# A change to a kernel

A Trainium2 kernel in raw Bass. Each change is traced through the code before it is run; then its result is given, and at the end why.

## The inputs

From the reference program:

~~~python
kernel_name = 'mk_cond_resid_d2_seqx_r2_10ffca'
_drawn_inputs = setup_inputs
def setup_inputs(seed: int=0):
    np.random.seed(seed)
    _w = jnp.asarray
    def _rec_inputs():
        import jax
        import jax.numpy as jnp
        _rk = jax.random.key(seed)
        x = -7.109e-05 + 0.9999 * jax.random.normal(jax.random.fold_in(_rk, 1), (8, 1024, 512), jnp.float32)
        _lenS = 1024 - jax.random.randint(jax.random.fold_in(_rk, 7), (8,), 0, max(1, 1024 // 4) + 1, jnp.int32)
        _lenS2 = 1024 - jax.random.randint(jax.random.fold_in(_rk, 8), (8,), 0, max(1, 1024 // 4) + 1, jnp.int32)
        cond_1024 = -0.00356592 + 0.997978 * jax.random.normal(jax.random.fold_in(_rk, 11), (8, 512), jnp.float32)
        return (x, cond_1024)
    x, cond_1024 = _rec_inputs()
    def _L0_cond_setup():
        import jax, jax.numpy as jnp
        import numpy as np
        import math
        N, T, D, H = (128, 256, 512, 512)
        key = jax.random.key(seed)
        k1, k2, k3, k4 = jax.random.split(key, 4)
        x = jax.random.normal(k1, (N, T, D), dtype=jnp.float32)
        h0 = jax.random.normal(k2, (N, H), dtype=jnp.float32)
        Wx = jax.random.normal(k3, (D, H), dtype=jnp.float32) / math.sqrt(D)
        Wh = jax.random.normal(k4, (H, H), dtype=jnp.float32) / math.sqrt(H)
        b = jnp.zeros((H,), dtype=jnp.float32)
        return {'x': x, 'h0': h0, 'Wx': Wx, 'Wh': Wh, 'b': b}
    _L0_cond_all = _L0_cond_setup()
    _L0_cond_in = {k: v for k, v in _L0_cond_all.items() if k in ('Wx', 'Wh', 'b')}
    del _L0_cond_all
    def _L1_cond_setup():
        import jax, jax.numpy as jnp
        import numpy as np
        N, T, D, H = (128, 256, 512, 512)
        key = jax.random.key(seed)
        k1, k2, k3, k4 = jax.random.split(key, 4)
        x = jax.random.normal(k1, (N, T, D), dtype=jnp.float32)
        h0 = jax.random.normal(k2, (N, H), dtype=jnp.float32)
        Wx = jax.random.normal(k3, (D, H), dtype=jnp.float32) / np.sqrt(D)
        Wh = jax.random.normal(k4, (H, H), dtype=jnp.float32) / np.sqrt(H)
        b = jnp.zeros((H,), dtype=jnp.float32)
        return {'x': x, 'h0': h0, 'Wx': Wx, 'Wh': Wh, 'b': b}
    _L1_cond_all = _L1_cond_setup()
    _L1_cond_in = {k: v for k, v in _L1_cond_all.items() if k in ('Wx', 'Wh', 'b')}
    del _L1_cond_all
    return {'x': x, 'cond_1024': cond_1024, 'L0_cond_Wx': _L0_cond_in['Wx'], 'L0_cond_Wh': _L0_cond_in['Wh'], 'L0_cond_b': _L0_cond_in['b'], 'L1_cond_Wx': _L1_cond_in['Wx'], 'L1_cond_Wh': _L1_cond_in['Wh'], 'L1_cond_b': _L1_cond_in['b']}
def setup_inputs(seed=0):
    import zlib
    import numpy as np
    out = dict(_drawn_inputs(seed))
    spreads = {'L0_cond_b': (0.0, 0.1), 'L1_cond_b': (0.0, 0.1)}
    factors = {}
    for name, (base, spread) in spreads.items():
        noise = np.random.default_rng([zlib.crc32(name.encode()), seed]).standard_normal(out[name].shape)
        drawn = base * np.exp(spread * noise) if base else spread * noise
        out[name] = jnp.asarray(drawn.astype(out[name].dtype))
    for name, factor in factors.items():
        out[name] = (out[name] * factor).astype(out[name].dtype)
    return out
~~~

## The kernel

This version passes the check below.

~~~python
from contextlib import ExitStack
import numpy as np
import concourse.bass as bass
from concourse import mybir
F32 = mybir.dt.float32
BF16 = mybir.dt.bfloat16
ALU = mybir.AluOpType
ACT = mybir.ActivationFunctionType
P = 128
B, T, D = 8, 1024, 512
KC = D // P
QG = 4
S4 = 4
ROWS = S4 * B
COLS = KC * B
GRP = S4 * COLS
NG = T // S4
DMA = 16
RING = 8
HALF = 4 * (P + B)
LAG = RING
WARM = 8
FIRST = 2
AFTER = T // RING - 1
END = AFTER + 3
LAYERS = (0, 1)
def number(l, s):
    n = s - LAG * l
    return n if 0 <= n < T else None
ORDER = [(l, n) for s in range(T + LAG) for l in LAYERS if (n := number(l, s)) is not None]
STEP_AT = {step: i + 1 for i, step in enumerate(ORDER)}
PROJECT = ({0: (1, 3), 1: (0, 0)}, {0: (0, 1), 1: (0, 2)}, {0: (0, 3), 1: (1, 0)}, {0: (1, 1), 1: (1, 2)})
def build(nc, x, h_init, weights, out):
    ctx = ExitStack()
    with ctx:
        def sb(name, shape, dt=F32):
            return ctx.enter_context(nc.sbuf_tensor(name, shape, dt))
        def sem(name):
            return ctx.enter_context(nc.semaphore(name))
        wx = [sb(f"wx{l}", [P, KC, D]) for l in LAYERS]
        wh = [sb(f"wh{l}", [P, KC, D]) for l in LAYERS]
        bias = [sb(f"bias{l}", [P, P]) for l in LAYERS]
        zeros = sb("zeros", [P, P], BF16)
        h_first = sb("h_first", [P, COLS])
        h = [sb(f"h{l}", [P, 2 * HALF + B]) for l in LAYERS]
        zt = [[sb(f"zt{l}_{i}", [P, P]) for i in range(2)] for l in LAYERS]
        x_pe, x_dve, x_mid, x_out = ([sb(f"{name}{j}", [P, GRP]) for j in range(2)]
                                     for name in ("x_pe", "x_dve", "x_mid", "x_out"))
        ps = [[ctx.enter_context(nc.psum_tensor(f"ps{l}_{i}", [P, 512], F32)) for i in range(2)] for l in LAYERS]
        s_wx0 = [sem(f"wx0_loaded{k}") for k in range(KC)]
        s_wx1 = sem("wx1_loaded")
        s_wh = [sem(f"wh_loaded{l}") for l in LAYERS]
        s_bias = sem("bias_loaded")
        s_zeros = sem("zeros_made")
        s_marked = sem("banks_marked")
        s_clear = sem("cleared")
        s_first = sem("h_first_loaded")
        s_hinit = sem("h_first_placed")
        x_first = [sem(f"x_first{j}") for j in range(2)]
        seeded = sem("seeded")
        rec_done = sem("rec_done")
        zt_done = sem("zt_done")
        x_used = sem("x_pe_used")
        mid_done = sem("mid_done")
        out_done = sem("out_done")
        h_last = sem("h_last")
        x_pe_loaded = [sem(f"x_pe_loaded{j}") for j in range(2)]
        x_dve_loaded = [sem(f"x_dve_loaded{j}") for j in range(2)]
        out_free = [sem(f"out_free{j}") for j in range(2)]
        h_done = [sem(f"h_done{j}") for j in range(2)]
        def h_count(l, n):
            s = n + LAG * l
            steps = [(m, t) for t in range(s - s % S4, s + 1) for m in LAYERS
                     if number(m, t) is not None and (m, number(m, t)) != (0, T - 1)]
            return h_done[s // S4 % 2], steps.index((l, s)) + 1
        block = ctx.enter_context(nc.Block())
        def window(n):
            w = n % RING
            return w // 4 * HALF + w % 4 * P + (32 if w % 4 == 3 else 0), B * ((n + 1) % 4)
        def h_of(l, n):
            at, off = window(n)
            return h[l][:, at:at + P].rearrange("p (k r) -> p k r", r=ROWS)[:, :, off:off + B]
        def h_group(l, c):
            at = c % 2 * HALF + B
            return h[l][:, at:at + HALF].rearrange("p (s z) -> p s z", s=S4)[:, :, 0:P].rearrange(
                "p s (k r) -> p s k r", r=ROWS)[:, :, :, 0:B]
        def x_group(xs, c):
            return xs[c % 2][:, :].rearrange("p (k s b) -> p s k b", s=S4, b=B)
        @block.sync
        def _(sp):
            def load(xs, loaded, c):
                sp.dma_start(xs[c % 2][:, :], x[:, c, :]).then_inc(loaded[c % 2], DMA)
            sp.dma_start(x_pe[0][:, :], x[:, 0, :]).then_inc(x_first[0], DMA)
            for k in range(KC):
                sp.dma_start(wx[0][:, k, :], weights[0][0][:, k, :]).then_inc(s_wx0[k], DMA)
            sp.dma_start(x_pe[1][:, :], x[:, 1, :]).then_inc(x_first[1], DMA)
            load(x_dve, x_dve_loaded, 0)
            load(x_dve, x_dve_loaded, 1)
            sp.wait_ge(s_wh[0], DMA)
            sp.dma_start(wx[1][:, :, :], weights[1][0]).then_inc(s_wx1, DMA)
            sp.dma_start(wh[1][:, :, :], weights[1][1]).then_inc(s_wh[1], DMA)
            for c in range(1, NG + 4):
                if c >= 4:
                    sp.wait_ge(out_done, c - 3)
                    sp.dma_start(out[:, c - 4, :], x_out[c % 2][:, :]).then_inc(out_free[c % 2], DMA)
                if 2 <= c < NG:
                    sp.wait_ge(mid_done, c - 1)
                    load(x_dve, x_dve_loaded, c)
                if 2 <= c + 1 < NG:
                    sp.wait_ge(x_used, c)
                    load(x_pe, x_pe_loaded, c + 1)
            for e in out_free:
                sp.wait_ge(e, NG // 2 * DMA)
        @block.tensor
        def _(pe):
            def bank(l, c, g):
                return ps[l][c % 2][32 * g:32 * g + 32, 0:P]
            def project(l, c, k):
                src = (x_mid if l else x_pe)[c % 2][:, k * ROWS:(k + 1) * ROWS]
                for g in range(QG):
                    mm = pe.matmul(bank(l, c, g), src, wx[l][:, k, g * P:(g + 1) * P], start=False, stop=False,
                                   skip_group_check=True, tile_position=(0, 32 * g))
                if l == 0 and k == KC - 1:
                    mm.then_inc(x_used, 1)
            def recur(l, n):
                at, _ = window(n - 1)
                if n:
                    pe.wait_ge(*h_count(l, n - 1))
                for k in range(KC):
                    for g in range(QG):
                        mm = pe.matmul(bank(l, n // S4, g), h[l][:, at + k * ROWS:at + (k + 1) * ROWS],
                                       wh[l][:, k, g * P:(g + 1) * P], start=False, stop=k == KC - 1,
                                       skip_group_check=True, tile_position=(0, 32 * g))
                mm.then_inc(rec_done, 1)
            def projection(s, half):
                l, k = PROJECT[s % S4][half]
                c = (s - 6) // S4 if l else s // S4 + 1
                if 0 <= c < NG:
                    if k == 0 and (l, c) == (0, 1):
                        pe.wait_ge(x_first[1], DMA)
                    if k == 0 and l == 0 and c in (2, 3):
                        pe.wait_ge(seeded, c + 3)
                    if k == 0 and (l, c) == (1, 0):
                        pe.wait_ge(s_wx1, DMA)
                    if k == 0 and (l, c) == (1, NG - 1):
                        pe.wait_ge(mid_done, NG)
                    project(l, c, k)
            def turn(r):
                for s in range(RING * r, RING * (r + 1)):
                    if (n := number(0, s)) is not None:
                        recur(0, n)
                    projection(s, 0)
                    if (n := number(1, s)) is not None:
                        if n == 0:
                            pe.wait_ge(s_wh[1], DMA)
                        recur(1, n)
                    projection(s, 1)
            pe.wait_ge(s_zeros, 1)
            for i in range(WARM):
                for l in LAYERS:
                    for c in range(2):
                        for g in range(QG):
                            mm = pe.matmul(bank(l, c, g), zeros[:, 0:ROWS], zeros[:, :], start=True, stop=False,
                                           skip_group_check=True, tile_position=(0, 32 * g))
            mm.then_inc(s_marked, 1)
            pe.wait_ge(x_first[0], DMA)
            pe.wait_ge(seeded, 1)
            for k in range(KC):
                pe.wait_ge(s_wx0[k], DMA)
                project(0, 0, k)
            pe.wait_ge(s_wh[0], DMA)
            pe.wait_ge(s_hinit, 2)
            pe.wait_ge(seeded, 4)
            for r in range(FIRST):
                turn(r)
            with pe.Fori(0, AFTER - FIRST, 1):
                turn(FIRST)
            for r in range(AFTER, END):
                turn(r)
        @block.scalar
        def _(act):
            def seed(l, c):
                return act.activation(ps[l][c % 2][:, 0:P], bias[l][:, :], ACT.Copy)
            def tanh(l, n):
                if l == 0:
                    c = (n + 5) // S4
                    if n % S4 == 3 and 2 <= c < NG:
                        act.wait_ge(x_pe_loaded[c % 2], DMA * (c // 2))
                    c = (n - 5) // S4
                    if n % S4 == 1 and c >= 0:
                        act.wait_ge(mid_done, c + 1)
                act.wait_ge(zt_done, STEP_AT[l, n])
                src = zt[l][n % 2][:, :].rearrange("p (k r) -> p k r", r=ROWS)
                off = B * (n % S4)
                act.activation(h_of(l, n), src[:, :, off:off + B], ACT.Tanh).then_inc(
                    h_last if n == T - 1 else h_count(l, n)[0], 1)
                c = n // S4 + 2
                if n % S4 == S4 - 1 and c < NG:
                    op = seed(l, c)
                    if l == 0 and c < 4:
                        op.then_inc(seeded, 1)
            def slot(s):
                last = None
                for l in LAYERS:
                    if (n := number(l, s)) is not None:
                        tanh(l, n)
                    if (m := number(l, s - 1)) is not None:
                        last = (l, m)
                if s % S4 == 0 and s:
                    done, count = h_count(*last)
                    act.sem_inc(done, -count)
            for l in LAYERS:
                act.dma_start(bias[l][:, :], weights[l][2]).then_inc(s_bias, DMA)
            act.dma_start(wh[0][:, :, :], weights[0][1]).then_inc(s_wh[0], DMA)
            act.wait_ge(s_marked, 1)
            act.wait_ge(s_bias, 2 * DMA)
            for l, c in ((0, 0), (0, 1), (1, 0), (1, 1)):
                seed(l, c).then_inc(seeded, 1)
            for s in range(T + LAG):
                slot(s)
        @block.gpsimd
        def _(pool):
            pool.dma_start(h_first[:, :], h_init).then_inc(s_first, DMA)
            for l in LAYERS:
                pool.memset(h[l][:, :], 0.0).then_inc(s_clear, 1)
        @block.vector
        def _(dve):
            def turn(l, n):
                dve.wait_ge(rec_done, STEP_AT[l, n])
                dve.transpose(zt[l][n % 2][:, :], ps[l][n // S4 % 2][:, 0:P]).then_inc(zt_done, 1)
            def sum_mid(c):
                dve.wait_ge(x_dve_loaded[c % 2], DMA * (c // 2 + 1))
                if c >= 2:
                    dve.wait_ge(out_done, c - 1)
                dve.tensor_tensor(x_group(x_mid, c), x_group(x_dve, c), h_group(0, c), ALU.add).then_inc(mid_done, 1)
            def sum_out(c):
                if c >= 2:
                    dve.wait_ge(out_free[c % 2], DMA * (c // 2))
                dve.tensor_tensor(x_group(x_out, c), x_group(x_mid, c), h_group(1, c), ALU.add).then_inc(out_done, 1)
            def slot(s):
                for l in LAYERS:
                    if (n := number(l, s)) is not None:
                        turn(l, n)
                if s % S4 == 0:
                    for l, total in ((1, sum_out), (0, sum_mid)):
                        n = s - LAG * l
                        if n == T:
                            dve.wait_ge(h_last, l + 1)
                        if 0 < n <= T:
                            total(n // S4 - 1)
            dve.memset(zeros[:, :], 0.0).then_inc(s_zeros, 1)
            dve.wait_ge(s_clear, 2)
            dve.wait_ge(s_first, DMA)
            for l in LAYERS:
                dve.tensor_copy(h_of(l, -1), h_first[:, :].rearrange("p (k b) -> p k b", k=KC)).then_inc(s_hinit, 1)
            for s in range(T + LAG + 1):
                slot(s)
def kernel(x, cond_1024, L0_cond_Wx, L0_cond_Wh, L0_cond_b, L1_cond_Wx, L1_cond_Wh, L1_cond_b):
    import concourse.bacc as bacc
    from concourse.bass_utils import run_bass_kernel_spmd
    packed = np.ascontiguousarray
    x, cond = np.asarray(x), np.asarray(cond_1024)
    arrays = {
        "x_t": packed(x.reshape(B, T // S4, S4, QG, KC, 32).transpose(3, 5, 1, 4, 2, 0).reshape(P, T // S4, GRP)),
        "cond_t": packed(cond.reshape(B, QG, KC, 32).transpose(1, 3, 2, 0).reshape(P, COLS)),
    }
    for l, (wx, wh, b) in enumerate(((L0_cond_Wx, L0_cond_Wh, L0_cond_b), (L1_cond_Wx, L1_cond_Wh, L1_cond_b))):
        for name, w in (("wx", wx), ("wh", wh)):
            arrays[f"{name}{l}_in"] = packed(
                np.asarray(w).reshape(QG, KC, 32, D).transpose(0, 2, 1, 3).reshape(P, KC, D))
        arrays[f"b{l}_in"] = packed(np.repeat(np.asarray(b).reshape(QG, P), 32, axis=0))
    nc = bacc.Bacc("TRN2", target_bir_lowering=False, num_devices=1)
    ap = {n: nc.dram_tensor(n, a.shape, mybir.dt.from_np(a.dtype), kind="ExternalInput").ap()
          for n, a in arrays.items()}
    out = nc.dram_tensor("out_t", (P, T // S4, GRP), F32, kind="ExternalOutput").ap()
    build(nc, ap["x_t"], ap["cond_t"], [(ap[f"wx{l}_in"], ap[f"wh{l}_in"], ap[f"b{l}_in"]) for l in (0, 1)], out)
    r = run_bass_kernel_spmd(nc, [arrays], core_ids=[0])
    got = np.asarray(r.results[0]["out_t"])
    return np.ascontiguousarray(
        got.reshape(QG, 32, T // S4, KC, S4, B).transpose(5, 2, 4, 0, 3, 1).reshape(B, T, D))
~~~

## The check

Each version is built for the chip and then run in the instruction-level simulator with its race detector on. The run must end, and the outputs must be finite and agree with the reference within bounds. A version can fail by a data race, a semaphore race, a deadlock, NaN or inf, wrong values, a read of memory that it has not written, or a refusal by the build. The simulator fills memory that was never written with NaN and refuses most reads of bytes that still belong to an earlier tile. The race detector takes semaphore waits and drains, with what follows from them, as order. Queue order serves between TensorE's matmuls and transposes, except in the row-tile case below; on another engine it does not order a compute instruction's write after an earlier compute instruction's read, whatever the distance. It also counts as data races, when nothing orders them, two engines on one PSUM bank and 32-partition quadrant, reads included; two matmuls from different row tiles of one tiling mode into one bank and quadrant; and two Pool instructions in which different Q7 cores both read or both write the same 16 partitions, the cores being counted from each operand's start partition. A wait on an engine's compute instruction covers its earlier compute instructions. Most reads of SBUF or PSUM bytes last written under another tensor's name are refused, padding included.

## Change 1, to the kernel above

~~~diff
--- before.py
+++ after.py
@@ -6,9 +6,12 @@
 BF16 = mybir.dt.bfloat16
 ALU = mybir.AluOpType
 ACT = mybir.ActivationFunctionType
+AX = mybir.AxisListType
 P = 128
 B, T, D = 8, 1024, 512
 KC = D // P
+KB = 2
+PARTS = 3
 QG = 4
 S4 = 4
 ROWS = S4 * B
@@ -29,37 +32,64 @@
     return n if 0 <= n < T else None
 ORDER = [(l, n) for s in range(T + LAG) for l in LAYERS if (n := number(l, s)) is not None]
 STEP_AT = {step: i + 1 for i, step in enumerate(ORDER)}
-PROJECT = ({0: (1, 3), 1: (0, 0)}, {0: (0, 1), 1: (0, 2)}, {0: (0, 3), 1: (1, 0)}, {0: (1, 1), 1: (1, 2)})
+PROJECT = (((0, 0), (0, 1)), ((0, 2), (1, 0)), ((1, 1), (1, 2)), ((1, 3), (0, 3)))
+BLOCKS = ((0, 1, 2), (1, 0, 2), (2, 1, 3), (3, 1, 2))
+LOWEST = (0, 0, 1, 1)
 def build(nc, x, h_init, weights, out):
     ctx = ExitStack()
     with ctx:
         def sb(name, shape, dt=F32):
             return ctx.enter_context(nc.sbuf_tensor(name, shape, dt))
+        def psum(name):
+            return ctx.enter_context(nc.psum_tensor(name, [P, 512], F32))
         def sem(name):
             return ctx.enter_context(nc.semaphore(name))
+        def upper(ap):
+            return ap.bitcast(BF16).rearrange("p (n two) -> p n two", two=2)[:, :, 1]
         wx = [sb(f"wx{l}", [P, KC, D]) for l in LAYERS]
         wh = [sb(f"wh{l}", [P, KC, D]) for l in LAYERS]
         bias = [sb(f"bias{l}", [P, P]) for l in LAYERS]
+        wh_rest = sb("wh_rest", [P, KB * D])
+        wh_part = sb("wh_part", [P, PARTS, KB * D], BF16)
         zeros = sb("zeros", [P, P], BF16)
+        ones = sb("ones", [P, P])
+        mask = sb("mask", [P, P])
         h_first = sb("h_first", [P, COLS])
-        h = [sb(f"h{l}", [P, 2 * HALF + B]) for l in LAYERS]
+        h0 = sb("h0", [P, 2 * HALF + B])
+        h1 = sb("h1", [P, RING * P])
+        z1 = [sb(f"z1_{i}", [P, COLS]) for i in range(2)]
         zt = [[sb(f"zt{l}_{i}", [P, P]) for i in range(2)] for l in LAYERS]
         x_pe, x_dve, x_mid, x_out = ([sb(f"{name}{j}", [P, GRP]) for j in range(2)]
                                      for name in ("x_pe", "x_dve", "x_mid", "x_out"))
-        ps = [[ctx.enter_context(nc.psum_tensor(f"ps{l}_{i}", [P, 512], F32)) for i in range(2)] for l in LAYERS]
+        ps0 = [psum(f"ps0_{i}") for i in range(2)]
+        ps_xw1 = [psum(f"ps_xw1_{i}") for i in range(2)]
+        ps_rec1 = [psum(f"ps_rec1_{i}") for i in range(2)]
         s_wx0 = [sem(f"wx0_loaded{k}") for k in range(KC)]
         s_wx1 = sem("wx1_loaded")
         s_wh = [sem(f"wh_loaded{l}") for l in LAYERS]
+        s_wrest = sem("wh_rest_made")
+        s_wpart = sem("wh_part_made")
         s_bias = sem("bias_loaded")
         s_zeros = sem("zeros_made")
+        s_ones = sem("ones_made")
+        s_mask = sem("mask_made")
         s_marked = sem("banks_marked")
         s_clear = sem("cleared")
         s_first = sem("h_first_loaded")
         s_hinit = sem("h_first_placed")
+        s_hrest = sem("h_first_rest")
+        s_hsplit = sem("h_first_split")
         x_first = [sem(f"x_first{j}") for j in range(2)]
-        seeded = sem("seeded")
+        s_seed = sem("first_banks_seeded")
+        seed0_done = sem("seed0_done")
+        seed1_done = sem("seed1_done")
+        proj1_done = sem("proj1_done")
+        zt1_done = sem("zt1_done")
+        z1_done = sem("z1_done")
+        rest_done = sem("rest_done")
+        split_done = sem("split_done")
         rec_done = sem("rec_done")
-        zt_done = sem("zt_done")
+        zt0_done = sem("zt0_done")
         x_used = sem("x_pe_used")
         mid_done = sem("mid_done")
         out_done = sem("out_done")
@@ -77,13 +107,23 @@
         def window(n):
             w = n % RING
             return w // 4 * HALF + w % 4 * P + (32 if w % 4 == 3 else 0), B * ((n + 1) % 4)
-        def h_of(l, n):
+        def h0_of(n):
             at, off = window(n)
-            return h[l][:, at:at + P].rearrange("p (k r) -> p k r", r=ROWS)[:, :, off:off + B]
-        def h_group(l, c):
+            return h0[:, at:at + P].rearrange("p (k r) -> p k r", r=ROWS)[:, :, off:off + B]
+        def h0_group(c):
             at = c % 2 * HALF + B
-            return h[l][:, at:at + HALF].rearrange("p (s z) -> p s z", s=S4)[:, :, 0:P].rearrange(
+            return h0[:, at:at + HALF].rearrange("p (s z) -> p s z", s=S4)[:, :, 0:P].rearrange(
                 "p s (k r) -> p s k r", r=ROWS)[:, :, :, 0:B]
+        def h1_step(n):
+            return h1[:, n % RING * P:(n % RING + 1) * P].rearrange("p (k r) -> p k r", r=ROWS)
+        def h1_bits(n):
+            return h1[:, n % RING * P:(n % RING + 1) * P].bitcast(BF16).rearrange(
+                "p (k r two) -> p k r two", r=ROWS, two=2)[:, :, :, 1]
+        def h1_cols(n, part):
+            at = BLOCKS[(n + 1) % S4][part] * B
+            return slice(at, at + B)
+        def h1_of(n):
+            return h1_step(n)[:, :, h1_cols(n, 0)]
         def x_group(xs, c):
             return xs[c % 2][:, :].rearrange("p (k s b) -> p s k b", s=S4, b=B)
         @block.sync
@@ -97,8 +137,8 @@
             load(x_dve, x_dve_loaded, 0)
             load(x_dve, x_dve_loaded, 1)
             sp.wait_ge(s_wh[0], DMA)
+            sp.dma_start(wh[1][:, :, :], weights[1][1]).then_inc(s_wh[1], DMA)
             sp.dma_start(wx[1][:, :, :], weights[1][0]).then_inc(s_wx1, DMA)
-            sp.dma_start(wh[1][:, :, :], weights[1][1]).then_inc(s_wh[1], DMA)
             for c in range(1, NG + 4):
                 if c >= 4:
                     sp.wait_ge(out_done, c - 3)
@@ -113,99 +153,143 @@
                 sp.wait_ge(e, NG // 2 * DMA)
         @block.tensor
         def _(pe):
-            def bank(l, c, g):
-                return ps[l][c % 2][32 * g:32 * g + 32, 0:P]
+            split_base = seed_base = 0
+            def rows(bank, g):
+                return bank[32 * g:32 * g + 32, 0:P]
             def project(l, c, k):
                 src = (x_mid if l else x_pe)[c % 2][:, k * ROWS:(k + 1) * ROWS]
+                bank = (ps_xw1 if l else ps0)[c % 2]
                 for g in range(QG):
-                    mm = pe.matmul(bank(l, c, g), src, wx[l][:, k, g * P:(g + 1) * P], start=False, stop=False,
+                    mm = pe.matmul(rows(bank, g), src, wx[l][:, k, g * P:(g + 1) * P], start=False, stop=False,
                                    skip_group_check=True, tile_position=(0, 32 * g))
-                if l == 0 and k == KC - 1:
-                    mm.then_inc(x_used, 1)
-            def recur(l, n):
+                if k == KC - 1:
+                    mm.then_inc(proj1_done if l else x_used, 1)
+            def recur0(n):
                 at, _ = window(n - 1)
                 if n:
-                    pe.wait_ge(*h_count(l, n - 1))
+                    pe.wait_ge(*h_count(0, n - 1))
                 for k in range(KC):
                     for g in range(QG):
-                        mm = pe.matmul(bank(l, n // S4, g), h[l][:, at + k * ROWS:at + (k + 1) * ROWS],
-                                       wh[l][:, k, g * P:(g + 1) * P], start=False, stop=k == KC - 1,
+                        mm = pe.matmul(rows(ps0[n // S4 % 2], g), h0[:, at + k * ROWS:at + (k + 1) * ROWS],
+                                       wh[0][:, k, g * P:(g + 1) * P], start=False, stop=k == KC - 1,
                                        skip_group_check=True, tile_position=(0, 32 * g))
+                mm.then_inc(rec_done, 1)
+            def recur1(n):
+                bank = ps_rec1[n % 2]
+                if n:
+                    pe.wait_ge(*h_count(1, n - 1))
+                else:
+                    pe.wait_ge(s_wh[1], DMA)
+                    pe.wait_ge(seed1_done, 1)
+                for k in range(KB, KC):
+                    for g in range(QG):
+                        pe.matmul(rows(bank, g), h1_step(n - 1)[:, k, :], wh[1][:, k, g * P:(g + 1) * P],
+                                  start=False, stop=False, skip_group_check=True, tile_position=(0, 32 * g))
+                if n:
+                    pe.wait_ge(split_done, n - split_base)
+                else:
+                    pe.wait_ge(s_hsplit, 1)
+                    pe.wait_ge(s_wpart, PARTS)
+                for k in range(KB):
+                    for i in range(PARTS):
+                        for g in range(QG):
+                            at = k * D + g * P
+                            mm = pe.matmul(rows(bank, g), h1_bits(n - 1)[:, k, :], wh_part[:, i, at:at + P],
+                                           start=False, stop=k == KB - 1 and i == PARTS - 1, skip_group_check=True,
+                                           tile_position=(0, 32 * g))
                 mm.then_inc(rec_done, 1)
             def projection(s, half):
                 l, k = PROJECT[s % S4][half]
-                c = (s - 6) // S4 if l else s // S4 + 1
+                c = (s - 5) // S4 if l else s // S4 + 1
                 if 0 <= c < NG:
                     if k == 0 and (l, c) == (0, 1):
                         pe.wait_ge(x_first[1], DMA)
-                    if k == 0 and l == 0 and c in (2, 3):
-                        pe.wait_ge(seeded, c + 3)
+                    if k == 0 and l == 0 and c >= 2:
+                        pe.wait_ge(seed0_done, c - 1 - seed_base)
                     if k == 0 and (l, c) == (1, 0):
                         pe.wait_ge(s_wx1, DMA)
-                    if k == 0 and (l, c) == (1, NG - 1):
-                        pe.wait_ge(mid_done, NG)
+                        pe.wait_ge(mid_done, 1)
                     project(l, c, k)
             def turn(r):
                 for s in range(RING * r, RING * (r + 1)):
                     if (n := number(0, s)) is not None:
-                        recur(0, n)
+                        recur0(n)
                     projection(s, 0)
                     if (n := number(1, s)) is not None:
-                        if n == 0:
-                            pe.wait_ge(s_wh[1], DMA)
-                        recur(1, n)
+                        recur1(n)
                     projection(s, 1)
+            def taken(r):
+                return RING * r - 1 - LAG, 2 * r - 1
             pe.wait_ge(s_zeros, 1)
             for i in range(WARM):
-                for l in LAYERS:
-                    for c in range(2):
-                        for g in range(QG):
-                            mm = pe.matmul(bank(l, c, g), zeros[:, 0:ROWS], zeros[:, :], start=True, stop=False,
-                                           skip_group_check=True, tile_position=(0, 32 * g))
+                for bank in (*ps0, *ps_xw1, *ps_rec1):
+                    for g in range(QG):
+                        mm = pe.matmul(rows(bank, g), zeros[:, 0:ROWS], zeros[:, :], start=True, stop=False,
+                                       skip_group_check=True, tile_position=(0, 32 * g))
             mm.then_inc(s_marked, 1)
             pe.wait_ge(x_first[0], DMA)
-            pe.wait_ge(seeded, 1)
+            pe.wait_ge(s_seed, 1)
             for k in range(KC):
                 pe.wait_ge(s_wx0[k], DMA)
                 project(0, 0, k)
             pe.wait_ge(s_wh[0], DMA)
             pe.wait_ge(s_hinit, 2)
-            pe.wait_ge(seeded, 4)
+            pe.wait_ge(s_seed, 4)
             for r in range(FIRST):
                 turn(r)
+            split_base, seed_base = taken(FIRST)
+            pe.sem_inc(split_done, -split_base)
+            pe.sem_inc(seed0_done, -seed_base)
             with pe.Fori(0, AFTER - FIRST, 1):
                 turn(FIRST)
+                pe.sem_inc(split_done, taken(FIRST)[0] - taken(FIRST + 1)[0])
+                pe.sem_inc(seed0_done, taken(FIRST)[1] - taken(FIRST + 1)[1])
+            split_base, seed_base = taken(AFTER)
             for r in range(AFTER, END):
                 turn(r)
         @block.scalar
         def _(act):
             def seed(l, c):
-                return act.activation(ps[l][c % 2][:, 0:P], bias[l][:, :], ACT.Copy)
-            def tanh(l, n):
-                if l == 0:
-                    c = (n + 5) // S4
-                    if n % S4 == 3 and 2 <= c < NG:
-                        act.wait_ge(x_pe_loaded[c % 2], DMA * (c // 2))
-                    c = (n - 5) // S4
-                    if n % S4 == 1 and c >= 0:
-                        act.wait_ge(mid_done, c + 1)
-                act.wait_ge(zt_done, STEP_AT[l, n])
-                src = zt[l][n % 2][:, :].rearrange("p (k r) -> p k r", r=ROWS)
+                return act.activation((ps_xw1 if l else ps0)[c % 2][:, 0:P], bias[l][:, :], ACT.Copy)
+            def begin1(n):
+                c, t = n // S4, n % S4
+                if t == 0:
+                    act.wait_ge(proj1_done, c + 1)
+                act.activation(ps_rec1[n % 2][:, 0:P], ps_xw1[c % 2][:, 0:P], ACT.Copy,
+                               scale=mask[:, 32 * t:32 * t + 1]).then_inc(seed1_done, 1)
+            def tanh0(n):
+                c = (n + 5) // S4
+                if n % S4 == 3 and 2 <= c < NG:
+                    act.wait_ge(x_pe_loaded[c % 2], DMA * (c // 2))
+                act.wait_ge(zt0_done, n + 1)
+                src = zt[0][n % 2][:, :].rearrange("p (k r) -> p k r", r=ROWS)
                 off = B * (n % S4)
-                act.activation(h_of(l, n), src[:, :, off:off + B], ACT.Tanh).then_inc(
-                    h_last if n == T - 1 else h_count(l, n)[0], 1)
-                c = n // S4 + 2
-                if n % S4 == S4 - 1 and c < NG:
-                    op = seed(l, c)
-                    if l == 0 and c < 4:
-                        op.then_inc(seeded, 1)
+                act.activation(h0_of(n), src[:, :, off:off + B], ACT.Tanh).then_inc(
+                    h_last if n == T - 1 else h_count(0, n)[0], 1)
+            def tanh1(n):
+                if n % S4 == 0:
+                    act.wait_ge(mid_done, n // S4 + 2)
+                act.wait_ge(z1_done, n + 1)
+                act.activation(h1_of(n), z1[n % 2][:, :].rearrange("p (k b) -> p k b", k=KC), ACT.Tanh).then_inc(
+                    h_count(1, n)[0], 1)
             def slot(s):
                 last = None
                 for l in LAYERS:
-                    if (n := number(l, s)) is not None:
-                        tanh(l, n)
-                    if (m := number(l, s - 1)) is not None:
+                    if (m := number(l, s - 1)) is not None and (l, m) != (0, T - 1):
                         last = (l, m)
+                if (n := number(0, s)) is not None:
+                    tanh0(n)
+                    c = n // S4 + 2
+                    if n % S4 == S4 - 1 and c < NG:
+                        seed(0, c).then_inc(seed0_done, 1)
+                if (n := number(1, s + 1)) is not None:
+                    begin1(n)
+                c = s // S4 - 1
+                if s % S4 == 0 and 2 <= c < NG:
+                    act.wait_ge(seed1_done, S4 * (c - 1))
+                    seed(1, c)
+                if (n := number(1, s)) is not None:
+                    tanh1(n)
                 if s % S4 == 0 and s:
                     done, count = h_count(*last)
                     act.sem_inc(done, -count)
@@ -215,44 +299,89 @@
             act.wait_ge(s_marked, 1)
             act.wait_ge(s_bias, 2 * DMA)
             for l, c in ((0, 0), (0, 1), (1, 0), (1, 1)):
-                seed(l, c).then_inc(seeded, 1)
+                seed(l, c).then_inc(s_seed, 1)
+            act.wait_ge(s_mask, 1)
             for s in range(T + LAG):
                 slot(s)
         @block.gpsimd
         def _(pool):
             pool.dma_start(h_first[:, :], h_init).then_inc(s_first, DMA)
-            for l in LAYERS:
-                pool.memset(h[l][:, :], 0.0).then_inc(s_clear, 1)
+            pool.memset(h0[:, :], 0.0).then_inc(s_clear, 1)
+            pool.memset(h1[:, :], 0.0).then_inc(s_clear, 1)
+            pool.wait_ge(s_wh[1], DMA)
+            full, rest = wh[1][:, 0:KB, :].rearrange("p k d -> p (k d)"), wh_rest[:, :]
+            pool.tensor_tensor(rest, full, upper(full), ALU.subtract).then_inc(s_wrest, 1)
+            pool.tensor_copy(wh_part[:, 0, :], upper(full)).then_inc(s_wpart, 1)
+            pool.wait_ge(s_wrest, 1)
+            pool.tensor_copy(wh_part[:, 1, :], upper(rest)).then_inc(s_wpart, 1)
+            pool.tensor_tensor(wh_part[:, 2, :], rest, upper(rest), ALU.subtract).then_inc(s_wpart, 1)
         @block.vector
         def _(dve):
-            def turn(l, n):
-                dve.wait_ge(rec_done, STEP_AT[l, n])
-                dve.transpose(zt[l][n % 2][:, :], ps[l][n // S4 % 2][:, 0:P]).then_inc(zt_done, 1)
+            def turn0(n):
+                dve.wait_ge(rec_done, STEP_AT[0, n])
+                dve.transpose(zt[0][n % 2][:, :], ps0[n // S4 % 2][:, 0:P]).then_inc(zt0_done, 1)
+            def turn1(n):
+                dve.wait_ge(rec_done, STEP_AT[1, n])
+                dve.transpose(zt[1][n % 2][:, :], ps_rec1[n % 2][:, 0:P]).then_inc(zt1_done, 1)
+            def total1(n):
+                at = LOWEST[n % S4] * B
+                dve.wait_ge(zt1_done, n + 1)
+                dve.tensor_reduce(z1[n % 2][:, :].rearrange("p (k b) -> p k b", k=KC),
+                                  zt[1][n % 2][:, :].rearrange("p (k r) -> p k r", r=ROWS)[
+                                      :, :, at:at + PARTS * B].rearrange("p k (i b) -> p k b i", b=B),
+                                  AX.X, ALU.add).then_inc(z1_done, 1)
+            def rest(n, part):
+                step, to, of = h1_step(n), h1_cols(n, part), h1_cols(n, part - 1)
+                return dve.tensor_tensor(step[:, 0:KB, to], step[:, 0:KB, of], h1_bits(n)[:, 0:KB, of], ALU.subtract)
+            def split1(n):
+                dve.wait_ge(*h_count(1, n))
+                rest(n, 1).then_inc(rest_done, 1)
+                dve.wait_ge(rest_done, n + 1)
+                rest(n, 2).then_inc(split_done, 1)
             def sum_mid(c):
                 dve.wait_ge(x_dve_loaded[c % 2], DMA * (c // 2 + 1))
                 if c >= 2:
                     dve.wait_ge(out_done, c - 1)
-                dve.tensor_tensor(x_group(x_mid, c), x_group(x_dve, c), h_group(0, c), ALU.add).then_inc(mid_done, 1)
+                if c == NG - 1:
+                    dve.wait_ge(h_last, 1)
+                dve.tensor_tensor(x_group(x_mid, c), x_group(x_dve, c), h0_group(c), ALU.add).then_inc(mid_done, 1)
             def sum_out(c):
                 if c >= 2:
                     dve.wait_ge(out_free[c % 2], DMA * (c // 2))
-                dve.tensor_tensor(x_group(x_out, c), x_group(x_mid, c), h_group(1, c), ALU.add).then_inc(out_done, 1)
+                for t in range(S4):
+                    n = S4 * c + t
+                    dst = x_out[c % 2][:, :].rearrange("p (k s b) -> p k s b", s=S4, b=B)[:, :, t, :]
+                    src = x_mid[c % 2][:, :].rearrange("p (k s b) -> p k s b", s=S4, b=B)[:, :, t, :]
+                    op = dve.tensor_tensor(dst, src, h1_of(n), ALU.add)
+                op.then_inc(out_done, 1)
             def slot(s):
-                for l in LAYERS:
-                    if (n := number(l, s)) is not None:
-                        turn(l, n)
+                if (n := number(0, s)) is not None:
+                    turn0(n)
                 if s % S4 == 0:
-                    for l, total in ((1, sum_out), (0, sum_mid)):
-                        n = s - LAG * l
-                        if n == T:
-                            dve.wait_ge(h_last, l + 1)
-                        if 0 < n <= T:
-                            total(n // S4 - 1)
+                    if 0 <= (c := s // S4 - 3) < NG:
+                        sum_out(c)
+                    if 0 <= (c := s // S4 - 1) < NG:
+                        sum_mid(c)
+                if (n := number(1, s)) is not None:
+                    turn1(n)
+                    total1(n)
+                    split1(n)
             dve.memset(zeros[:, :], 0.0).then_inc(s_zeros, 1)
+            dve.memset(ones[:, :], 0.0).then_inc(s_ones, 1)
+            dve.wait_ge(s_ones, 1)
+            for t in range(S4):
+                at = (ROWS + B) * t
+                dve.memset(ones[:, at:at + B], 1.0).then_inc(s_ones, 1)
+            dve.wait_ge(s_ones, 1 + S4)
+            dve.transpose(mask[:, :], ones[:, :]).then_inc(s_mask, 1)
             dve.wait_ge(s_clear, 2)
             dve.wait_ge(s_first, DMA)
-            for l in LAYERS:
-                dve.tensor_copy(h_of(l, -1), h_first[:, :].rearrange("p (k b) -> p k b", k=KC)).then_inc(s_hinit, 1)
+            for dst in (h0_of(-1), h1_of(-1)):
+                dve.tensor_copy(dst, h_first[:, :].rearrange("p (k b) -> p k b", k=KC)).then_inc(s_hinit, 1)
+            dve.wait_ge(s_hinit, 2)
+            rest(-1, 1).then_inc(s_hrest, 1)
+            dve.wait_ge(s_hrest, 1)
+            rest(-1, 2).then_inc(s_hsplit, 1)
             for s in range(T + LAG + 1):
                 slot(s)
 def kernel(x, cond_1024, L0_cond_Wx, L0_cond_Wh, L0_cond_b, L1_cond_Wx, L1_cond_Wh, L1_cond_b):
~~~

### Trace

1. Hunks in order.
 - Constants: `KB`, `PARTS`, `BLOCKS`, `LOWEST` and a new `PROJECT` order.
 - Allocations: `wh_rest`, `wh_part`, `ones`, `mask` and `z1` are new. `h` becomes `h0` and `h1`. The PSUM banks become `ps0`, `ps_xw1` and `ps_rec1`. Many semaphores are added.
 - Views: `h1_step`, `h1_bits`, `h1_cols`, `h1_of`.
 - SP: `wh[1]` is loaded before `wx[1]`.
 - TensorE: `recur0`, `recur1`, new projection waits, and decrements of `split_done` and `seed0_done`.
 - ScalarE: `begin1`, `tanh0`, `tanh1`, a new slot order. The `mid_done` wait moves from layer 0 to layer 1.
 - Pool: three bf16 parts of `wh[1]`.
 - VectorE: `turn0`, `turn1`, `total1`, `split1`, the mask, new guards on the sums.

2. Are there enough banks, and are the accumulate bits set? Six [P, 512] fp32 tensors take six of the eight banks. The warm loop runs over `(*ps0, *ps_xw1, *ps_rec1)` with `start=True` on columns 0:P of every quadrant, so the bits are left set. The Trainium skill's PSUM page says ScalarE writes do not alter them, so a later `start=False` matmul adds onto the seed.

3. Does the split arithmetic close? For step n, t = n%4. `BLOCKS[t][0]` is t, and the block sets are {0,1,2}, {1,0,2}, {2,1,3}, {3,1,2}. `LOWEST` starts the three-block sums at 0, 0, 1, 1, which covers each set. For k >= 2 the other blocks hold the zeros of Pool's memset, because slot n%8 always has the same t. The mask: `ones` has columns 40t to 40t+7 set, and the 32x32 block transpose makes `mask[p, 32t]` equal 1 for p%32 in 8t to 8t+7. So the projected sum enters only block t's rows. The upper halves of h, its rest and the second rest, times three parts of the weight, add up close to fp32.

4. Are the new operands legal and written first? Pool works in SBUF only, waits for `s_wh[1]`, and waits for `s_wrest` before reading `wh_rest`. `recur1(0)` waits for `s_hsplit` and `s_wpart` at 3 before the split matmuls. The fp32 matmuls before these read k = 2, 3 of `h1`, placed under `s_hinit` at 2. PSUM writes stay fp32.

5. Projection of layer 1: c = (s-5)//4. For c = 0 the k order is 0 at s=5, 1 and 2 at s=6, 3 at s=7. The k=0 part waits for `mid_done` 1, met by `sum_mid(0)` in VectorE slot 4. For c = 2, s=13 follows `recur1(5)`, which waits for `tanh1(4)` in ScalarE slot 12, and `seed(1, 2)` precedes that in the same slot. So the seed comes before the projection. At c >= 1 `recur1` at slot 4c+5 waits for `split_done`, which follows `sum_mid(c)` on VectorE.

6. Can `begin1` meet TensorE in a bank? `begin1(n)` writes `ps_rec1[n % 2]` in slot n+7. The previous user n-2 was transposed before `tanh1(n-2)` passed its `z1_done` wait in slot n+6. It reads `ps_xw1` after `proj1_done` c+1, and the next writes there go to the other bank. The reseed waits for `seed1_done` 4(c-1), so all reads of c-2 are over. No conflict follows.

7. `h_done` decrements: VectorE now waits on these counts too, in `split1`. In slot s%4 == 0 ScalarE decrements after `tanh1(s-8)`, whose `z1_done` wait follows VectorE's `split1` of slot s-1 and TensorE's `recur1` of slot s. At s=8 the last step is (0, 7), count 4, consumed by `recur0(8)`. At s=1024 the last is (1, 1015), count 7, since (0, 1023) is excluded. All match.

8. `split_done` and `seed0_done`: after the first two turns TensorE has waited for 7 and 3, and `taken(2)` gives (7, 3). Each loop trip removes 8 and 2. `taken(127)` gives (1007, 253) for the tail. The counts agree.

9. The removed layer 0 `mid_done` wait: does `tanh0(8)` overwrite slot 0 before `sum_mid(0)` has read it? `zt0_done` 9 comes from `turn0(8)`, after `sum_mid(0)` in VectorE slot 4. In general the read is in slot 4c+4 and the first overwrite in 4c+8, so the order holds.

10. The added wait in `tanh1`: `if n % S4 == 0: act.wait_ge(mid_done, n // S4 + 2)`. It guards the reuse of `h1` slots read by `sum_out`. First trip, n=0, slot 8: needs 2. VectorE slot 8 runs `sum_mid(1)` before `turn1(0)`, so 2 is reached. Middle, n=400, slot 408: needs 102. VectorE slot 408 has c = 408//4 - 1 = 101, giving 102. Last, n=1020, slot 1028: needs 255 + 2 = 257. VectorE slot 1028 has c = 256, and the guard `0 <= (c := s // S4 - 1) < NG` with NG = 256 refuses it.

11. Can another increment supply the 257th? `mid_done` is incremented only in `sum_mid`, once per c from 0 to 255, and nothing in the last slots adds to it. The wait has no condition on n, unlike the old form, which asked for c + 1 at most. ScalarE therefore stops before `tanh1(1020)`. VectorE then stops in `split1(1020)` on `h_count(1, 1020)`, TensorE in `recur1(1021)`, and SP on `out_done` 256.

12. Remaining places. `z1[n % 2]` is rewritten after `split1(n-2)` waited for `tanh1(n-2)`. `zt[1]` is rewritten after that same chain covers `total1(n-2)`. `x_mid` is rewritten after `out_done` c-1 and after TensorE has passed project(1, c-2). `sum_mid(NG - 1)` waits for `h_last` 1, incremented only by `tanh0(1023)`. No earlier race or illegal operand shows.

13. Weighing: the only fault found is the unmeetable wait of step 10. It lies on every schedule, with all accesses before it ordered and finite. The forecast is a hang near the end of the run, in ScalarE slot 1028, with `mid_done` standing at 256 against 257.

Verdict before the run: it deadlocks (chance of passing: 3 in 100).

### Result

The version deadlocked.

~~~text
DeadlockException: Deadlock detected!
simulate(): machine quiescent with 52 timeline(s) still parked — deadlock:
  core 0 I-10612: parked on SemWait { wait: SyncWait { sync_type: semaphore, id: 132, ant_name: Some("mid_done"), wait_mode: sem_ge_imm, wait_value: Some(257), wait_reg: None }, receive_overhead_ns: 4 }
  core 0 I-1590: parked on SemWait { wait: SyncWait { sync_type: semaphore, id: 133, ant_name: Some("out_done"), wait_mode: sem_ge_imm, wait_value: Some(256), wait_reg: None }, receive_overhead_ns: 0 }
  core 0 I-22906: parked on SemWait { wait: SyncWait { sync_type: semaphore, id: 142, ant_name: Some("h_done1"), wait_mode: sem_ge_imm, wait_value: Some(1), wait_reg: None }, receive_overhead_ns: 7 }
[cut]
~~~

## Trying a fix

Step 10 found it: `I-10612` is that `mid_done` wait at 257; `out_done` 256 and `h_done1` 1 are step 11's followers (the list is cut). A repair must ask only for `sum_mid(c)`, c = `n // S4`: it follows `sum_out(c - 2)`, the old slots' reader.

~~~diff
--- before.py
+++ after.py
@@ -269,5 +269,5 @@
             def tanh1(n):
                 if n % S4 == 0:
-                    act.wait_ge(mid_done, n // S4 + 2)
+                    act.wait_ge(mid_done, n // S4 + 1)
                 act.wait_ge(z1_done, n + 1)
                 act.activation(h1_of(n), z1[n % 2][:, :].rearrange("p (k b) -> p k b", k=KC), ACT.Tanh).then_inc(
~~~

The wait now runs from 1 at n=0 to 256 at n=1020, all supplied. `sum_out(c - 2)` and `sum_mid(c)` share VectorE slot 4c+4 in that order, so the reuse of `h1` stays guarded. `sum_mid(c + 1)` is uncounted but ordered after `sum_mid(c)`. The tail counts close: `split1(1023)` needs 4 on `h_done1`, and `sum_out(255)` runs in slot 1032. The remaining risk is a race or wrong values that the hang hid, such as the decrements of `split_done`. Chance of passing: 88 in 100.

The patched version passed the check.

The run confirms that the count 256 is reached and that the last steps, hidden by the hang, are ordered and finite; it was not run on a chip. The decrements of `split_done`, named as a hidden risk, all ran before the hang; what it hid there is the last waits on the reduced count. The patch cures the fault and gives up nothing. "A repair must ask only for `sum_mid(c)`" is too strong: the later `z1_done` wait for n + 1 already follows `sum_out(c - 2)` on VectorE, so by the code the `mid_done` wait could also go (not run).

## Why change 1 failed

A wait for at least a count is met only if the program's increments reach it: the rule is arithmetic in the code. Before the change ScalarE's `mid_done` wait stood in layer 0's `tanh` with c = (n - 5) // 4, so its last trip, n = 1021, asked for 255 of 256. A chip would hang too (not run), since the waits and increments are the program's own.

The trace in hindsight. The forecast before the first run was right. Step 10 decided it by running the last trip, and step 11 settled that nothing else supplies the count. One phrase of step 11 is false: the wait does have a condition on n, `n % S4 == 0`, and the old form had no upper bound on n either. Step 10 gives the wait as the guard of the `h1` slots, but the `z1_done` wait after it orders that reuse as well. The failing run did not test the values or the unreached last steps; the patched version's run did, and found no second fault.

To carry over. When a wait's count or its producer's range changes, such as to a group index plus two, evaluate the wait on the last trip and compare it with the total number of increments that the producer's own loop guard allows.
